# A change to a kernel

A Trainium2 kernel in Tile for eight cores. Each change is traced through the code before it is run; then its result is given, and at the end why.

## The inputs

From the reference program:

~~~python
kernel_name = 'mk_vit_tower_d1_tok_img1024_r4_007efb'
~~~

The reference program's inputs, by name, type and shape, before any split over the cores:

~~~text
x: bfloat16 [64, 3, 96, 96]
L0_tok_W: bfloat16 [256, 768]
L0_tok_b: bfloat16 [256]
L0_attn_g1: bfloat16 [256]
L0_attn_b1: bfloat16 [256]
L0_attn_Wa: bfloat16 [256, 256]
L0_attn_ba: bfloat16 [256]
L0_attn_Wb: bfloat16 [256, 256]
L0_attn_bb: bfloat16 [256]
L0_attn_Wc: bfloat16 [256, 256]
L0_attn_bc: bfloat16 [256]
L0_attn_g2: bfloat16 [256]
L0_attn_b2: bfloat16 [256]
L0_attn_W1: bfloat16 [256, 1024]
L0_attn_bm1: bfloat16 [1024]
L0_attn_W2: bfloat16 [1024, 256]
L0_attn_bm2: bfloat16 [256]
L0_ffn_w_q: bfloat16 [256, 2048]
L0_ffn_bn_gamma: bfloat16 [2048]
L0_ffn_bn_beta: bfloat16 [2048]
L0_ffn_keys: bfloat16 [8, 64, 2, 128]
L0_ffn_down_embed: bfloat16 [4096, 256]
L0_ffn_up_embed: bfloat16 [4096, 256]
~~~

## The kernel

This version passes the check below.

~~~python
import numpy as np
import ml_dtypes
import concourse.bass as bass
from concourse import mybir
from concourse.masks import make_identity
F32 = mybir.dt.float32
BF16 = mybir.dt.bfloat16
I32 = mybir.dt.int32
I16 = mybir.dt.int16
F16 = mybir.dt.float16
ALU = mybir.AluOpType
ACT = mybir.ActivationFunctionType
AX = mybir.AxisListType
EPS = 1e-5
WARM = [(None, 11), ("w", 8), ("tok", 14), ("y0", 16), ("y1", 16)]
T = 288
TS = [128, 128, 32]
TO = [0, 128, 256]
NT = 3
HALF = [[0], [1, 2]]
HN = [128, 160]
HO = [0, 128]
D = 256
GROUPS = [list(range(8))]
def input_shard_spec():
    return {"x": (("core_a", "core_b", "hbm"), None, None, None)}
def _pos():
    d = D // 2
    w = np.power(np.float64(10000.0), 2.0 * np.arange(d) / d).astype(np.float32)
    w = w.astype(np.float64)
    return np.stack([np.sin(w), np.cos(w)], axis=1).reshape(-1).astype(np.float32)
def kernel(tc, ins, outs):
    nc = tc.nc
    out = outs[0]
    pos = _pos()
    pos_hi = pos.astype(ml_dtypes.bfloat16)
    pos_lo = (pos - pos_hi.astype(np.float32)).astype(ml_dtypes.bfloat16)
    pos_t = nc.inline_tensor(np.stack([pos_hi, pos_lo]), name="posemb")
    def nosync(later, earlier):
        tc.add_manual_dep(later.ins, earlier.ins.name,
                          mybir.DependencyInfo(mybir.DependencyClass.NoSync, mybir.DependencyReason.DATA), reason="order")
    with tc.sbuf_pool(name="cst", bufs=1) as cst, tc.sbuf_pool(name="wk", bufs=2) as wk, \
            tc.psum_pool(name="ps", bufs=4) as ps, tc.psum_pool(name="pacc", bufs=1) as pacc:
        marks = {}
        def bank(dtype=F32):
            return ps.tile([128, 512 if dtype == F32 else 1024], dtype, tag="b", name="b", bufs=5)
        ely = tc.sbuf_pool(name="ely", bufs=1)
        el = ely.__enter__()
        X = el.tile([48, 3, 16, 96], BF16, name="X")
        Wt = el.tile([128, 2, 768], BF16, name="Wt")
        rows3 = cst.tile([128, D], BF16, name="rows3")
        bm2r = cst.tile([128, D], BF16, name="bm2r")
        V = cst.tile([128, 128], BF16, name="V")
        nc.vector.memset(rows3[:], 0.0)
        V2 = cst.tile([32, 128], BF16, name="V2")
        nc.gpsimd.memset(V[:], 0.0)
        x = ins["x"]
        def ldx(c, eng):
            eng.dma_start(out=X[:, c].rearrange("k p w -> k (p w)"),
                          in_=x[:, c, :, :].rearrange("n (h p) w -> n h (p w)", p=16))
        wsrc = ins["L0_tok_W"][:, :].rearrange("(a e) k -> e a k", a=2)
        ident = cst.tile([128, 128], BF16, name="identt")
        ldx(0, nc.sync)
        ldx(1, nc.scalar)
        ldx(2, nc.sync)
        nc.scalar.dma_start(out=Wt[:, 0], in_=wsrc[:, 0])
        nc.sync.dma_start(out=Wt[:, 1], in_=wsrc[:, 1])
        make_identity(nc, ident[:])
        nc.vector.memset(bm2r[:], 0.0)
        nc.scalar.dma_start(out=rows3[0:1, :], in_=ins["L0_tok_b"][:].rearrange("(o d) -> o d", o=1))
        nc.gpsimd.dma_start(out=rows3[1:3, :], in_=pos_t[:, :])
        nc.scalar.preload_act_table(ACT.Sigmoid)
        voff = {}
        rows = {0: 0, 1: 0}
        def ldv(nm, k, v=0):
            voff[nm] = rows[v]
            nc.sync.dma_start(out=(V, V2)[v][rows[v]:rows[v] + k, :], in_=ins[nm][:].rearrange("(a b) -> a b", b=128))
            rows[v] += k
        for nm in ("g1", "b1"):
            ldv("L0_attn_" + nm, 2)
        Wg = el.tile([128, 3, 2, D], BF16, name="Wg")
        for i, nm in enumerate(["a", "b", "c"]):
            nc.sync.dma_start(out=Wg[:, i], in_=ins["L0_attn_W" + nm][:, :].rearrange("(a p) e -> p a e", a=2))
            ldv("L0_attn_b" + nm, 2)
        W1 = el.tile([128, 2, 1024], BF16, name="W1")
        nc.sync.dma_start(out=W1[:], in_=ins["L0_attn_W1"][:, :].rearrange("(a p) e -> p a e", a=2))
        ldv("L0_attn_g2", 2)
        ldv("L0_attn_b2", 2)
        ldv("L0_attn_bm1", 8)
        nc.gpsimd.dma_start(out=bm2r[0:1, :], in_=ins["L0_attn_bm2"][:].rearrange("(o d) -> o d", o=1))
        W2 = el.tile([128, 8, D], BF16, name="W2")
        nc.sync.dma_start(out=W2[:], in_=ins["L0_attn_W2"][:, :].rearrange("(a p) e -> p a e", a=8))
        Wq = el.tile([128, 2, 2048], BF16, name="Wq")
        nc.sync.dma_start(out=Wq[:], in_=ins["L0_ffn_w_q"][:, :].rearrange("(a p) e -> p a e", a=2))
        ldv("L0_ffn_bn_gamma", 16, 1)
        ldv("L0_ffn_bn_beta", 16, 1)
        DT = cst.tile([128, 2, 4096], BF16, name="DT")
        for q in range(4):
            nc.sync.dma_start_transpose(out=DT[:, :, 1024 * q:1024 * q + 1024], in_=ins["L0_ffn_down_embed"][1024 * q:1024 * q + 1024, :])
        KT = cst.tile([128, 1024], BF16, name="KT")
        nc.sync.dma_start_transpose(out=KT[:], in_=ins["L0_ffn_keys"][:, :, :, :].rearrange("h k p d -> (h k p) d"))
        UP = cst.tile([128, 32, D], BF16, name="UP")
        for q in range(2):
            nc.sync.dma_start(out=UP[:, 16 * q:16 * q + 16], in_=ins["L0_ffn_up_embed"][:, :].rearrange("(p c) d -> p c d", c=32)[:, 16 * q:16 * q + 16])
        zer = cst.tile([128, D], BF16, name="zer")
        nc.vector.memset(zer[:], 0.0)
        ones = cst.tile([128, 128], BF16, name="ones")
        nc.vector.memset(ones[:], 1.0)
        nhalf = cst.tile([128, 4], F32, name="nhalf")
        nc.vector.memset(nhalf[:], -0.5)
        accb = [pacc.tile([128, 512], F32, name="acc%d" % t, tag="acc%d" % t) for t in range(2)]
        acc = [accb[0][:, 0:D], accb[1][:, 0:D], accb[1][:, D:2 * D]]
        Xp = el.tile([48, 3, 6, 256], BF16, name="Xp")
        WtT = el.tile([128, 6, D], BF16, name="WtT")
        XT = el.tile([128, 6, 64, 6], BF16, name="XT")
        nc.vector.memset(XT[:, :, 48:64].rearrange("p k n w -> p k (n w)"), 0.0)
        for c in range(3):
            nc.vector.tensor_copy(Xp[:, c].rearrange("k w (p q) -> k w p q", q=16), X[:, c].rearrange("k p (w q) -> k w p q", q=16))
            p = bank(BF16)
            for hf in range(2):
                for w in range(6):
                    o = (hf * 6 + w) * 48
                    nc.tensor.transpose(p[:, o:o + 48], Xp[:, c, w, hf * 128:hf * 128 + 128], ident[0:48, 0:48])
            dst = XT[:, c * 2:c * 2 + 2, 0:48].rearrange("p k n w -> p k w n")
            src = p[:, 0:576].rearrange("p (k w n) -> p k w n", k=2, w=6)
            if c == 1:
                nc.scalar.copy(dst, src)
            else:
                nc.vector.tensor_copy(dst, src)
        for a in range(2):
            p = bank(BF16)
            for c in range(3):
                for hf in range(2):
                    kk = c * 2 + hf
                    wtr = nc.tensor.transpose(p[:, kk * 128:kk * 128 + 128], Wt[:, a, hf * 384 + c:hf * 384 + 384:3], ident[:])
            nc.scalar.copy(WtT[:, :, a * 128:a * 128 + 128], p[:, 0:768].rearrange("p (k e) -> p k e", e=128))
        XTf = XT[:].rearrange("p k n w -> p k (n w)")
        hp0, hp1 = bank(), bank()
        hsrc = [hp0[:, 0:D], hp1[:, 0:D], hp1[:, D:2 * D]]
        tokmm = {}
        marks["w"] = wtr
        def tok(t, kk):
            if kk < 6:
                l, rr = XTf[:, kk, TO[t]:TO[t] + 128], WtT[:, kk, :]
            else:
                l, rr = ones[:], rows3[:]
            i = nc.tensor.matmul(hsrc[t], lhsT=l, rhs=rr, start=(kk == 0 and t < 2), stop=(kk == 6), skip_group_check=True)
            if kk == 0 and t == 2:
                nosync(i, tokmm[1])
            if kk == 0:
                tokmm[t] = i
            return i
        for kk in range(4):
            for t in range(NT):
                tok(t, kk)
        for t in range(NT):
            for kk in range(4, 7):
                marks["tok"] = tok(t, kk)
        VC = cst.tile([128, 32], F32, name="VC")
        vps = bank(BF16)
        nc.tensor.transpose(vps[:, 0:128], V[:], ident[:])
        nc.scalar.copy(VC[:], vps[:, 0:32])
        def col(nm, i):
            o = voff[nm] + i
            return VC[:, o:o + 1]
        def words(n, nm, step):
            w = cst.tile([128, n], F32, name=nm)
            nc.gpsimd.iota(w[:].bitcast(I32), pattern=[[0, n // 64], [step, 64]], base=0, channel_multiplier=0)
            return w
        KW = [[words(512, "kw%d%d" % (t, pp), 64 if pp == 0 else 1) for pp in range(2)] for t in range(2)]
        KW2 = [words(128, "kw2%d" % pp, 64 if pp == 0 else 1) for pp in range(2)]
        def hi(ap):
            return ap.bitcast(F16).rearrange("p (n two) -> p n two", two=2)[:, :, 1]
        def lo(ap):
            return ap.bitcast(I16).rearrange("p (n two) -> p n two", two=2)[:, :, 0]
        ident2 = cst.tile([128, 32], BF16, name="ident2")
        nc.gpsimd.memset(ident2[:], 0.0)
        for hg in range(4):
            nc.gpsimd.affine_select(out=ident2[:], in_=ident2[:], compare_op=ALU.not_equal, fill=1.0, base=-32 * hg,
                                    pattern=[[-1, 32]], channel_multiplier=1)
        mask4 = cst.tile([128, 4, 16], BF16, name="mask4")
        nc.gpsimd.memset(mask4[:], 0.0)
        for hg in range(4):
            nc.gpsimd.memset(mask4[32 * hg:32 * hg + 32, hg, :], 1.0)
        def stats(hf, srcs, name):
            ts = HALF[hf]
            mv = cst.tile([128, len(ts), 2], F32, name="%smv%d" % (name, hf))
            for i, t in enumerate(ts):
                st = wk.tile([128, 6], F32, name="bnst", tag="bnst", bufs=3)
                nc.vector.bn_stats(st[:], srcs[t])
                nc.vector.bn_aggr(mv[:, i, :], st[:])
            return mv
        def rstd(hf, mv, coefs, name):
            k = len(HALF[hf])
            ve = cst.tile([128, len(coefs), k], F32, name="%sve%d" % (name, hf))
            rs = cst.tile([128, len(coefs), k], F32, name="%srs%d" % (name, hf))
            for i, (mul, add) in enumerate(coefs):
                nc.vector.tensor_scalar(ve[:, i], mv[:, :, 1], float(mul), float(add), ALU.mult, ALU.add)
            marks[name + str(hf)] = nc.gpsimd.tensor_tensor(rs[:].rearrange("p a b -> p (a b)"), ve[:].rearrange("p a b -> p (a b)"),
                                    nhalf[:, 0:len(coefs) * k], ALU.pow)
            return rs
        def norm(hf, dst, srcs, mv, rs):
            for i, t in enumerate(HALF[hf]):
                nc.vector.tensor_scalar(dst[:, t], srcs[t], mv[:, i, 0:1], rs[:, i:i + 1], ALU.subtract, ALU.mult)
        def transp(hf, xh, dst, g=None, b=None):
            p = bank()
            n = HN[hf]
            first = None
            for c in range(2):
                for t in HALF[hf]:
                    o = c * n + TO[t] - HO[hf]
                    i = nc.tensor.matmul(p[:, o:o + TS[t]], lhsT=xh[:, t, c * 128:c * 128 + 128], rhs=ident[:, 0:TS[t]], start=True, stop=True, skip_group_check=True)
                    first = first or i
            sl = slice(HO[hf], HO[hf] + n)
            if g is None:
                nc.scalar.copy(dst[:, 0, sl], p[:, 0:n])
                nc.vector.tensor_copy(dst[:, 1, sl], p[:, n:2 * n])
                return first
            else:
                nc.scalar.activation(dst[:, 0, sl], p[:, 0:n], ACT.Identity, bias=col(b, 0), scale=col(g, 0))
                nc.vector.tensor_scalar(dst[:, 1, sl], p[:, n:2 * n], col(g, 1), col(b, 1), ALU.mult, ALU.add)
        class Chain:
            def __init__(self):
                self.last = None
            def mm(self, *a, **k):
                i = nc.tensor.matmul(*a, skip_group_check=True, **k)
                if self.last is not None and k["start"]:
                    nosync(i, self.last)
                self.last = i
                return i
        def biasmm(ch, dst, nm, i, n):
            rr = voff[nm] + i
            ch.mm(dst, lhsT=V[:], rhs=ident[:, rr:rr + 1].broadcast_to((128, n)), start=True, stop=False)
        xh = el.tile([128, NT, D], BF16, name="xh")
        x1 = el.tile([128, NT, D], BF16, name="x1")
        hb = el.tile([128, NT, D], BF16, name="hb")
        hT = el.tile([128, 2, T], BF16, name="hT")
        yT = el.tile([128, 2, 384], BF16, name="yT")
        nc.gpsimd.memset(yT[:, :, T:384], 0.0)
        stt = [el.tile([128, 2, HN[hf]], BF16, name="stt%d" % hf) for hf in range(2)]
        xh2 = el.tile([128, NT, D], BF16, name="xh2")
        h2T = el.tile([128, 2, T], BF16, name="h2T")
        gT = el.tile([128, 8, 384], BF16, name="gT")
        nc.gpsimd.memset(gT[:, :, T:384], 0.0)
        xh3 = el.tile([128, NT, D], BF16, name="xh3")
        x4T = cst.tile([128, 2, T], BF16, name="x4T")
        accl = {}
        def amm(t, o0, o1, lhsT, rhs, start=False, stop=False, m=128):
            return nc.tensor.matmul(acc[t][0:m, o0:o1], lhsT=lhsT, rhs=rhs, start=start, stop=stop, skip_group_check=True)
        def ln1(hf):
            mv = stats(hf, hsrc, "l1")
            rs = rstd(hf, mv, [(1.0 + EPS, EPS * EPS), (1.0, EPS)], "r1")
            norm(hf, xh, hsrc, mv, rs[:, 0])
            transp(hf, xh, hT, "L0_attn_g1", "L0_attn_b1")
            return mv, rs
        def ln1_rest(hf, mv, rs):
            norm(hf, x1, hsrc, mv, rs[:, 1])
            for t in HALF[hf]:
                nc.scalar.copy(hb[:, t], hsrc[t])
                i = amm(t, 0, D, ident[:], x1[:, t], start=(t < 2))
                if t == 2:
                    nosync(i, accl[1])
                accl[t] = i
        sig_i = []
        def ssm(hf, lnr):
            n = HN[hf]
            sl = slice(HO[hf], HO[hf] + n)
            gt = []
            for gi, (nm, fn) in enumerate([("L0_attn_ba", ACT.Sigmoid), ("L0_attn_bb", ACT.Tanh), ("L0_attn_bc", ACT.Sigmoid)]):
                p = bank()
                ch = Chain()
                for ec in range(2):
                    dst = p[:, ec * n:ec * n + n]
                    biasmm(ch, dst, nm, ec, n)
                    for k in range(2):
                        ch.mm(dst, lhsT=Wg[:, gi, k, ec * 128:ec * 128 + 128], rhs=hT[:, k, sl], start=False, stop=(k == 1))
                g = el.tile([128, 2, n], F32 if gi < 2 else BF16, name="g%d%d" % (hf, gi))
                sig_i.append(nc.scalar.activation(g[:].rearrange("p a b -> p (a b)"), p[:, 0:2 * n], fn))
                gt.append(g)
            ga, gb, gc = gt
            nu = el.tile([128, 2, n], F32, name="nu%d" % hf)
            nc.vector.scalar_tensor_tensor(nu[:], ga[:], 1.0, gb[:], ALU.subtract, ALU.mult)
            for s0 in range(0, T, 36):
                if HO[hf] <= s0 < HO[hf] + n:
                    nc.vector.memset(ga[:, :, s0 - HO[hf]], 0.0)
            for ec in range(2):
                init = 0.0 if hf == 0 else stt[0][:, ec, HN[0] - 1:HN[0]]
                nc.vector.tensor_tensor_scan(stt[hf][:, ec], ga[:, ec], nu[:, ec], init, ALU.mult, ALU.subtract)
            nc.vector.tensor_tensor(yT[:, :, sl], gc[:], stt[hf][:], ALU.mult)
            ln1_rest(hf, *lnr)
            for t in HALF[hf]:
                for c in range(2):
                    marks["y%d" % hf] = amm(t, c * 128, c * 128 + 128, yT[:, c, TO[t]:TO[t] + 128], ident[:], stop=(c == 1))
        def ln2(hf):
            mv = stats(hf, acc, "l2")
            rs = rstd(hf, mv, [(1.0, EPS)], "r2")
            norm(hf, xh2, acc, mv, rs[:, 0])
            transp(hf, xh2, h2T, "L0_attn_g2", "L0_attn_b2")
        gel_i = []
        def mlp(hf):
            n = HN[hf]
            sl = slice(HO[hf], HO[hf] + n)
            per = 512 // n
            for t in HALF[hf]:
                amm(t, 0, D, ident[:], hb[:, t])
                amm(t, 0, D, ones[:], bm2r[:])
            for h0 in range(0, 8, per):
                hs = range(h0, min(8, h0 + per))
                p = bank()
                ch = Chain()
                for hc in hs:
                    dst = p[:, (hc - h0) * n:(hc - h0) * n + n]
                    biasmm(ch, dst, "L0_attn_bm1", hc, n)
                    for k in range(2):
                        ch.mm(dst, lhsT=W1[:, k, hc * 128:hc * 128 + 128], rhs=h2T[:, k, sl], start=False, stop=(k == 1))
                gl = nc.scalar.activation(gT[:, h0:h0 + len(hs), sl], p[:, 0:len(hs) * n].rearrange("p (h n) -> p h n", n=n), ACT.Gelu)
                nosync(gl, gpl)
                gel_i.append(gl)
            for hc in range(8):
                for t in HALF[hf]:
                    amm(t, 0, D, gT[:, hc, TO[t]:TO[t] + 128], W2[:, hc, :], stop=(hc == 7))
        def ln3(hf):
            mv = stats(hf, acc, "l3")
            rs = rstd(hf, mv, [(1.0, EPS)], "r3")
            norm(hf, xh3, acc, mv, rs[:, 0])
            return transp(hf, xh3, x4T)
        qT = cst.tile([128, 16, T], BF16, name="qT")
        bst = cst.tile([128, 2, 16, 6], F32, name="bst")
        qch = Chain()
        def query(hf):
            n = HN[hf]
            sl = slice(HO[hf], HO[hf] + n)
            per = 512 // n
            for j0 in range(0, 16, per):
                js = range(j0, min(16, j0 + per))
                p = bank()
                ch = qch
                for j in js:
                    dst = p[:, (j - j0) * n:(j - j0) * n + n]
                    for k in range(2):
                        ch.mm(dst, lhsT=Wq[:, k, j * 128:j * 128 + 128], rhs=x4T[:, k, sl], start=(k == 0), stop=(k == 1))
                for j in js:
                    nc.vector.bn_stats(bst[:, hf, j, :], p[:, (j - j0) * n:(j - j0) * n + n])
                nc.scalar.copy(qT[:, j0:j0 + len(js), sl], p[:, 0:len(js) * n].rearrange("p (h n) -> p h n", n=n))
        H = cst.tile([128, 32, T], BF16, name="H")
        DTv = DT[:].rearrange("d k (p c) -> d k c p", c=32)
        def hidden(hf, c0, c1, after):
            n = HN[hf]
            sl = slice(HO[hf], HO[hf] + n)
            per = 512 // n
            for a0 in range(c0, c1, per):
                cs = range(a0, min(c1, a0 + per))
                p = bank()
                ch = Chain()
                for c in cs:
                    for k in range(2):
                        ch.mm(p[:, (c - a0) * n:(c - a0) * n + n], lhsT=DTv[:, k, c], rhs=x4T[:, k, sl], start=(k == 0), stop=(k == 1))
                i = nc.scalar.activation(H[:, a0:a0 + len(cs), sl], p[:, 0:len(cs) * n].rearrange("p (h n) -> p h n", n=n), ACT.Gelu_apprx_tanh)
                nosync(i, after)
                hid_i.append(i)
        bv = bst[:].rearrange("p h j (two s) -> p h j two s", two=2)
        part = []
        loc = cst.tile([128, 2, 16], F32, name="loc")
        def partial(hf):
            w = HN[hf] / 2.0
            me, m2 = bv[:, hf, :, :, 1], bv[:, hf, :, :, 2]
            tm = cst.tile([128, 16, 2], F32, name="tm%d" % hf)
            s2 = cst.tile([128, 16], F32, name="s2%d" % hf)
            s3 = cst.tile([128, 16], F32, name="s3%d" % hf)
            lc = cst.tile([128, 2, 16], F32, name="lc%d" % hf) if hf == 0 else loc
            nc.vector.tensor_tensor(tm[:], me, me, ALU.mult)
            nc.vector.tensor_tensor(s2[:], m2[:, :, 0], m2[:, :, 1], ALU.add)
            nc.vector.tensor_tensor(s3[:], me[:, :, 0], me[:, :, 1], ALU.add)
            nc.vector.tensor_tensor(tm[:, :, 0], tm[:, :, 0], tm[:, :, 1], ALU.add)
            if hf == 1:
                nc.vector.tensor_tensor(s2[:], s2[:], part[0][:, 1], ALU.add)
                nc.vector.scalar_tensor_tensor(lc[:, 0], s3[:], w, part[0][:, 0], ALU.mult, ALU.add)
            else:
                nc.vector.tensor_scalar(lc[:, 0], s3[:], w, None, ALU.mult)
            nc.vector.scalar_tensor_tensor(lc[:, 1], tm[:, :, 0], w, s2[:], ALU.mult, ALU.add)
            part.append(lc)
        for hf in range(2):
            ssm(hf, ln1(hf))
        gpl = nc.scalar.preload_act_table(ACT.Gelu)
        for i in sig_i:
            nosync(gpl, i)
        ln2(0)
        mlp(0)
        ln2(1)
        ln3(0)
        mlp(1)
        g11a = nc.scalar.preload_act_table(ACT.Gelu_apprx_tanh)
        for i in gel_i:
            nosync(g11a, i)
        query(0)
        nosync(ln3(1), qch.last)
        partial(0)
        query(1)
        partial(1)
        hid_i = []
        hidden(0, 0, 32, g11a)
        spl = nc.scalar.preload_act_table(ACT.Sqrt)
        for i in hid_i:
            nosync(spl, i)
        VC2 = cst.tile([128, 32], F32, name="VC2")
        vps2 = bank(BF16)
        nc.tensor.transpose(vps2[:, 0:32], V2[:], ident[0:32, 0:32])
        nc.scalar.copy(VC2[:], vps2[:, 0:32])
        wp = pacc.tile([128, 512], F32, name="warm", tag="warm")
        for after, cnt in WARM:
            for i in range(cnt):
                w = nc.tensor.matmul(wp[:, 0:D], lhsT=zer[:, 0:128], rhs=zer[:], start=True, stop=True, skip_group_check=True)
                if after:
                    nosync(w, marks[after])
        iotaC = cst.tile([128, 32, 32], I16, name="iotaC")
        nc.gpsimd.iota(iotaC[:], pattern=[[1, 32], [0, 32]], base=0, channel_multiplier=0)
        iotaP = cst.tile([128, 128, 32], BF16, name="iotaP")
        for q in range(4):
            nc.gpsimd.iota(iotaP[:, 32 * q:32 * q + 32], pattern=[[1, 32], [0, 32]], base=32 * q, channel_multiplier=0,
                           allow_small_or_imprecise_dtypes=True)
        allst = cst.tile([128, 8, 32], F32, name="allst")
        tc.hold_ready_signals(GROUPS, marks["r31"].ins)
        with tc.collective(replica_groups=GROUPS, shared_outs=[allst[:]], sems=1) as cc:
            (recv,) = cc.sems
            cc.remote_dma_broadcast_einops(allst[:], loc[:].rearrange("p a b -> p (a b)"), remote_sem=recv, repeat="R p f -> S p R f")
            cc.wait_inc(recv, 16, acquire=[allst[:]])
        NTOT = 8.0 * T
        tot = cst.tile([128, 2, 16], F32, name="tot")
        nc.vector.tensor_reduce(tot[:].rearrange("p a b -> p (a b)"), allst[:].rearrange("p r f -> p f r"), AX.X, ALU.add)
        msq = cst.tile([128, 16], F32, name="msq")
        nc.vector.scalar_tensor_tensor(msq[:], tot[:, 0], -1.0 / (NTOT * NTOT), tot[:, 0], ALU.mult, ALU.mult)
        var = cst.tile([128, 16], F32, name="var")
        nc.vector.scalar_tensor_tensor(var[:], tot[:, 1], 1.0 / NTOT, msq[:], ALU.mult, ALU.add)
        nc.vector.tensor_scalar(var[:], var[:], 0.0, EPS, ALU.max, ALU.add)
        sd = cst.tile([128, 16], F32, name="sd")
        sq_i = nc.scalar.activation(sd[:], var[:], ACT.Sqrt)
        nosync(sq_i, spl)
        g11 = nc.scalar.preload_act_table(ACT.Gelu_apprx_tanh)
        nosync(g11, sq_i)
        rs = cst.tile([128, 16], F32, name="rsq")
        nc.vector.reciprocal(rs[:], sd[:])
        scl = cst.tile([128, 16], F32, name="scl")
        g0, b0 = voff["L0_ffn_bn_gamma"], voff["L0_ffn_bn_beta"]
        nc.vector.tensor_tensor(scl[:], rs[:], VC2[:, g0:g0 + 16], ALU.mult)
        KTs = cst.tile([128, 16, 64], BF16, name="KTs")
        KTv = KT[:].rearrange("d (h k p) -> d p h k", h=8, p=2)
        shf = cst.tile([128, 16], F32, name="shf")
        shb = cst.tile([128, 16], BF16, name="shb")
        nc.vector.scalar_tensor_tensor(shf[:], tot[:, 0], -1.0 / NTOT, scl[:], ALU.mult, ALU.mult)
        nc.vector.tensor_tensor(shb[:], shf[:], VC2[:, b0:b0 + 16], ALU.add)
        for pp in range(2):
            nc.vector.tensor_tensor(KTs[:, pp * 8:pp * 8 + 8], KTv[:, pp], scl[:, pp * 8:pp * 8 + 8].unsqueeze(2).broadcast_to((128, 8, 64)), ALU.mult)
        ely.__exit__(None, None, None)
        late = tc.sbuf_pool(name="late", bufs=1, reuse_waits="tile")
        lt = late.__enter__()
        def sim(dst, j, tsl, n):
            nc.tensor.matmul(dst, lhsT=qT[:, j, tsl], rhs=KTs[:, j, :], start=True, stop=False, skip_group_check=True)
            nc.tensor.matmul(dst, lhsT=shb[:, j:j + 1].broadcast_to((128, n)), rhs=KTv[:, j // 8, j % 8], start=False, stop=True, skip_group_check=True)
        def sims(t):
            tsl = slice(TO[t], TO[t] + TS[t])
            kw = KW[t] if t < 2 else KW2
            if t < 2:
                for pp in range(2):
                    p = bank()
                    for h in range(8):
                        sim(p[:, h * 64:h * 64 + 64], pp * 8 + h, tsl, 128)
                    nc.scalar.copy(hi(kw[pp][:]), p[:])
            else:
                p = bank()
                for hg in range(4):
                    for pp in range(2):
                        for hh in range(2):
                            o = (pp * 2 + hh) * 64
                            sim(p[32 * hg:32 * hg + 32, o:o + 64], pp * 8 + hg * 2 + hh, tsl, 32)
                for pp in range(2):
                    nc.scalar.copy(hi(kw[pp][:]), p[:, pp * 128:pp * 128 + 128])
        def topk(t):
            nh = 8 if t < 2 else 2
            kw = KW[t] if t < 2 else KW2
            VV = wk.tile([128, 2, nh, 8], F32, name="VV", tag="VV%d" % nh)
            for pp in range(2):
                for h in range(nh):
                    nc.vector.max(VV[:, pp, h, :], kw[pp][:, h * 64:h * 64 + 64])
            S = wk.tile([128, nh * 28], F32, name="S", tag="S%d" % nh)
            def grid(half, op):
                dst = half(S[:]).rearrange("p (h c) -> p h c", c=28)
                vx = half(VV[:, 0].rearrange("p h k -> p (h k)")).rearrange("p (h k) -> p h k", k=8)
                vy = half(VV[:, 1].rearrange("p h k -> p (h k)")).rearrange("p (h k) -> p h k", k=8)
                nc.vector.tensor_tensor(dst[:, :, 0:16].rearrange("p h (a b) -> p h a b", a=2),
                                        vx[:, :, 0:2].unsqueeze(3).broadcast_to((128, nh, 2, 8)),
                                        vy[:, :, 0:8].unsqueeze(2).broadcast_to((128, nh, 2, 8)), op)
                nc.vector.tensor_tensor(dst[:, :, 16:28].rearrange("p h (a b) -> p h a b", a=6),
                                        vx[:, :, 2:8].unsqueeze(3).broadcast_to((128, nh, 6, 2)),
                                        vy[:, :, 0:2].unsqueeze(2).broadcast_to((128, nh, 6, 2)), op)
            grid(lo, ALU.bitwise_or)
            grid(hi, ALU.add)
            R = wk.tile([128, nh * 8], F32, name="R", tag="R%d" % nh)
            for h in range(nh):
                nc.vector.max(R[:, h * 8:h * 8 + 8], S[:, h * 28:h * 28 + 28])
            P3 = wk.tile([128, 3, nh * 8], BF16, name="P3", tag="P3%d" % nh)
            ex = wk.tile([128, nh, 8], F32, name="ex", tag="ex%d" % nh)
            Rh = hi(R[:]).rearrange("p (h k) -> p h k", k=8)
            nc.vector.tensor_tensor(ex[:], Rh, Rh[:, :, 0:1].broadcast_to((128, nh, 8)), ALU.subtract)
            th = nc.scalar.activation(ex[:], ex[:], ACT.Tanh, scale=0.5)
            nosync(th, g11)
            PC = wk.tile([128, 2, nh * 8], I16, name="PC", tag="PC%d" % nh)
            nc.vector.tensor_scalar(PC[:, 0], lo(R[:]), 5, None, ALU.logical_shift_right)
            nc.vector.tensor_scalar(PC[:, 1], lo(R[:]), 31, None, ALU.bitwise_and)
            nc.gpsimd.tensor_copy(P3[:, 0:2], PC[:])
            nc.vector.tensor_scalar(ex[:], ex[:], -1.0, 1.0, ALU.mult, ALU.add)
            nc.vector.reciprocal(ex[:], ex[:])
            sm = wk.tile([128, nh], F32, name="sm", tag="sm%d" % nh)
            nc.vector.tensor_reduce(sm[:], ex[:], AX.X, ALU.add)
            nc.vector.tensor_scalar(sm[:], sm[:], -4.0, None, ALU.add)
            nc.vector.reciprocal(sm[:], sm[:])
            nc.vector.scalar_tensor_tensor(P3[:, 2].rearrange("p (h k) -> p h k", k=8), ex[:], -0.5,
                                           sm[:].unsqueeze(2).broadcast_to((128, nh, 8)), ALU.add, ALU.mult)
            if t == 2:
                Pz = wk.tile([128, 3, 4, 16], BF16, name="Pz", tag="Pz")
                nc.vector.tensor_tensor(Pz[:], P3[:].unsqueeze(2).broadcast_to((128, 3, 4, 16)),
                                        mask4[:].unsqueeze(1).broadcast_to((128, 3, 4, 16)), ALU.mult)
                P3 = Pz[:].rearrange("p a b c -> p a (b c)")
            else:
                P3 = P3[:]
            return P3
        def transpose(t, P3):
            npr = TS[t] // 2
            p = bank()
            for g in range(2):
                for q in range(3):
                    rhs = ident[:, 64 * g:64 * g + 64] if t < 2 else ident2[:, 16 * g:16 * g + 16]
                    nc.tensor.matmul(p[64 * g:64 * g + 64, q * npr:q * npr + npr], lhsT=P3[:, q, :], rhs=rhs, start=True, stop=True, skip_group_check=True)
            PT = wk.tile([128, 3, npr], BF16, name="PT", tag="PT%d" % npr)
            nc.scalar.copy(PT[:].rearrange("p a b -> p (a b)"), p[:, 0:3 * npr])
            PI = wk.tile([128, npr], I16, name="PI", tag="PI%d" % npr)
            nc.scalar.copy(PI[:], p[:, npr:2 * npr])
            PT = (PT, PI)
            return PT
        prevb = []
        def spread(t, PP, GH):
            PT, PI = PP
            npr = TS[t] // 2
            for u0 in range(0, npr, 32):
                n = min(32, npr - u0)
                A = lt.tile([128, 128, 32], BF16, name="A", tag="A", bufs=2)
                B0 = lt.tile([128, 32, 32], I16, name="B0", tag="B0", bufs=2)
                B1 = lt.tile([128, 32, 32], BF16, name="B1", tag="B1", bufs=2)
                usl = slice(u0, u0 + n)
                nc.vector.tensor_tensor(A[:, :, 0:n], PT[:, 0, usl].unsqueeze(1).broadcast_to((128, 128, n)), iotaP[:, :, 0:n], ALU.is_equal)
                b0 = nc.gpsimd.tensor_tensor(B0[:, :, 0:n], PI[:, usl].unsqueeze(1).broadcast_to((128, 32, n)), iotaC[:, 0:32, 0:n], ALU.is_equal)
                if prevb:
                    nosync(b0, prevb[-1])
                b1 = nc.gpsimd.tensor_tensor(B1[:, :, 0:n].bitcast(I16), B0[:, :, 0:n], PT[:, 2, usl].bitcast(I16).unsqueeze(1).broadcast_to((128, 32, n)), ALU.mult)
                prevb.append(b1)
                for v0 in range(0, n, 16):
                    gps = [bank(), bank()]
                    for v in range(v0, v0 + 16):
                        for g in range(2):
                            nc.tensor.matmul(gps[g][:, (v - v0) * 32:(v - v0) * 32 + 32], lhsT=A[64 * g:64 * g + 64, :, v], rhs=B1[64 * g:64 * g + 64, :, v], start=True, stop=True, skip_group_check=True)
                    for g in range(2):
                        o = g * npr + u0 + v0
                        Gs = wk.tile([128, 32, 16], BF16, name="Gs", tag="Gs", bufs=4)
                        nc.scalar.copy(Gs[:], gps[g][:].rearrange("p (u c) -> p c u", c=32))
                        nc.vector.tensor_tensor(GH[:, :, o:o + 16], Gs[:], H[:, :, TO[t] + o:TO[t] + o + 16], ALU.mult)
        def finish(t, GH):
            n = TS[t]
            for c in range(32):
                amm(t, 0, D, GH[:, c, 0:n], UP[:, c, :], stop=(c == 31), m=n)
            ob = wk.tile([128, D], BF16, name="ob", tag="ob")
            nc.scalar.copy(ob[0:n], acc[t][0:n])
            every = lt.tile([128, 8, D], BF16, name="every", tag="every%d" % t, bufs=1)
            with tc.collective(replica_groups=GROUPS, shared_outs=[every[0:n]], sems=1) as cc:
                (recv,) = cc.sems
                cc.remote_dma_broadcast_einops(every[0:n], ob[0:n], remote_sem=recv, repeat="R p f -> S p R f")
                cc.wait_inc(recv, 16, acquire=[every[0:n]])
            of = out[:, :, :].rearrange("n s d -> (n s) d").rearrange("(r k) d -> k r d", r=8)
            nc.sync.dma_start(out=of[TO[t]:TO[t] + n], in_=every[0:n])
        GHs = [lt.tile([128, 32, TS[t]], BF16, name="GH%d" % t, tag="GH%d" % t) for t in range(NT)]
        for t in (0, 2, 1):
            sims(t)
        P30 = topk(0)
        PT0 = transpose(0, P30)
        P31 = topk(1)
        hidden(1, 0, 32, g11)
        PT1 = transpose(1, P31)
        spread(0, PT0, GHs[0])
        P32 = topk(2)
        PT2 = transpose(2, P32)
        spread(1, PT1, GHs[1])
        spread(2, PT2, GHs[2])
        finish(0, GHs[0])
        finish(1, GHs[1])
        finish(2, GHs[2])
        late.__exit__(None, None, None)
~~~

## The check

Each version is built for the chip and then run in the instruction-level simulator with its race detector on. The run must end, and the outputs must be finite and agree with the reference within bounds. A version can fail by a data race, a semaphore race, a deadlock, NaN or inf, wrong values, a read of memory that it has not written, or a refusal by the build. The simulator fills memory that was never written with NaN and refuses most reads of bytes that still belong to an earlier tile. Tile gives a tile its slot at its first write; tiles of one tag take their slots in the order in which the code first writes them, while other ready work may be reordered; a deadlock over slots is found when the kernel is built. The race detector takes semaphore waits and drains, with what follows from them, as order. Queue order serves between TensorE's matmuls and transposes, except in the row-tile case below; on another engine it does not order a compute instruction's write after an earlier compute instruction's read, whatever the distance. It also counts as data races, when nothing orders them, two engines on one PSUM bank and 32-partition quadrant, reads included; two matmuls from different row tiles of one tiling mode into one bank and quadrant; and two Pool instructions in which different Q7 cores both read or both write the same 16 partitions, the cores being counted from each operand's start partition. A wait on an engine's compute instruction covers its earlier compute instructions. Most reads of SBUF or PSUM bytes last written under another tensor's name are refused, padding included.

## Change 1, to the kernel above

~~~diff
--- before.py
+++ after.py
@@ -106,7 +106,7 @@
         nc.vector.memset(zer[:], 0.0)
         ones = cst.tile([128, 128], BF16, name="ones")
         nc.vector.memset(ones[:], 1.0)
-        nhalf = cst.tile([128, 4], F32, name="nhalf")
+        nhalf = cst.tile([128, 16], F32, name="nhalf")
         nc.vector.memset(nhalf[:], -0.5)
         accb = [pacc.tile([128, 512], F32, name="acc%d" % t, tag="acc%d" % t) for t in range(2)]
         acc = [accb[0][:, 0:D], accb[1][:, 0:D], accb[1][:, D:2 * D]]
@@ -160,6 +160,8 @@
         vps = bank(BF16)
         nc.tensor.transpose(vps[:, 0:128], V[:], ident[:])
         nc.scalar.copy(VC[:], vps[:, 0:32])
+        g1 = VC[:, voff["L0_attn_g1"]:voff["L0_attn_g1"] + 2]
+        nc.vector.tensor_scalar(g1, g1, float((1.0 + EPS) ** -0.5), None, ALU.mult)
         def col(nm, i):
             o = voff[nm] + i
             return VC[:, o:o + 1]
@@ -190,14 +192,10 @@
                 nc.vector.bn_stats(st[:], srcs[t])
                 nc.vector.bn_aggr(mv[:, i, :], st[:])
             return mv
-        def rstd(hf, mv, coefs, name):
-            k = len(HALF[hf])
-            ve = cst.tile([128, len(coefs), k], F32, name="%sve%d" % (name, hf))
-            rs = cst.tile([128, len(coefs), k], F32, name="%srs%d" % (name, hf))
-            for i, (mul, add) in enumerate(coefs):
-                nc.vector.tensor_scalar(ve[:, i], mv[:, :, 1], float(mul), float(add), ALU.mult, ALU.add)
-            marks[name + str(hf)] = nc.gpsimd.tensor_tensor(rs[:].rearrange("p a b -> p (a b)"), ve[:].rearrange("p a b -> p (a b)"),
-                                    nhalf[:, 0:len(coefs) * k], ALU.pow)
+        def rstd(hf, mv, eps, name):
+            rs = cst.tile([128, len(eps), len(HALF[hf])], F32, name="%srs%d" % (name, hf))
+            for i, e in enumerate(eps):
+                marks[name + str(hf)] = nc.gpsimd.scalar_tensor_tensor(rs[:, i], mv[:, :, 1], float(e), nhalf[:, 0:len(HALF[hf])], ALU.add, ALU.pow)
             return rs
         def norm(hf, dst, srcs, mv, rs):
             for i, t in enumerate(HALF[hf]):
@@ -249,7 +247,7 @@
             return nc.tensor.matmul(acc[t][0:m, o0:o1], lhsT=lhsT, rhs=rhs, start=start, stop=stop, skip_group_check=True)
         def ln1(hf):
             mv = stats(hf, hsrc, "l1")
-            rs = rstd(hf, mv, [(1.0 + EPS, EPS * EPS), (1.0, EPS)], "r1")
+            rs = rstd(hf, mv, [EPS * EPS / (1.0 + EPS), EPS], "r1")
             norm(hf, xh, hsrc, mv, rs[:, 0])
             transp(hf, xh, hT, "L0_attn_g1", "L0_attn_b1")
             return mv, rs
@@ -293,7 +291,7 @@
                     marks["y%d" % hf] = amm(t, c * 128, c * 128 + 128, yT[:, c, TO[t]:TO[t] + 128], ident[:], stop=(c == 1))
         def ln2(hf):
             mv = stats(hf, acc, "l2")
-            rs = rstd(hf, mv, [(1.0, EPS)], "r2")
+            rs = rstd(hf, mv, [EPS], "r2")
             norm(hf, xh2, acc, mv, rs[:, 0])
             transp(hf, xh2, h2T, "L0_attn_g2", "L0_attn_b2")
         gel_i = []
@@ -321,7 +319,7 @@
                     amm(t, 0, D, gT[:, hc, TO[t]:TO[t] + 128], W2[:, hc, :], stop=(hc == 7))
         def ln3(hf):
             mv = stats(hf, acc, "l3")
-            rs = rstd(hf, mv, [(1.0, EPS)], "r3")
+            rs = rstd(hf, mv, [EPS], "r3")
             norm(hf, xh3, acc, mv, rs[:, 0])
             return transp(hf, xh3, x4T)
         qT = cst.tile([128, 16, T], BF16, name="qT")
@@ -399,9 +397,7 @@
         partial(1)
         hid_i = []
         hidden(0, 0, 32, g11a)
-        spl = nc.scalar.preload_act_table(ACT.Sqrt)
-        for i in hid_i:
-            nosync(spl, i)
+        hidden(1, 0, 32, g11a)
         VC2 = cst.tile([128, 32], F32, name="VC2")
         vps2 = bank(BF16)
         nc.tensor.transpose(vps2[:, 0:32], V2[:], ident[0:32, 0:32])
@@ -431,14 +427,9 @@
         nc.vector.scalar_tensor_tensor(msq[:], tot[:, 0], -1.0 / (NTOT * NTOT), tot[:, 0], ALU.mult, ALU.mult)
         var = cst.tile([128, 16], F32, name="var")
         nc.vector.scalar_tensor_tensor(var[:], tot[:, 1], 1.0 / NTOT, msq[:], ALU.mult, ALU.add)
-        nc.vector.tensor_scalar(var[:], var[:], 0.0, EPS, ALU.max, ALU.add)
-        sd = cst.tile([128, 16], F32, name="sd")
-        sq_i = nc.scalar.activation(sd[:], var[:], ACT.Sqrt)
-        nosync(sq_i, spl)
-        g11 = nc.scalar.preload_act_table(ACT.Gelu_apprx_tanh)
-        nosync(g11, sq_i)
+        nc.vector.tensor_scalar(var[:], var[:], 0.0, None, ALU.max)
         rs = cst.tile([128, 16], F32, name="rsq")
-        nc.vector.reciprocal(rs[:], sd[:])
+        nc.gpsimd.scalar_tensor_tensor(rs[:], var[:], EPS, nhalf[:], ALU.add, ALU.pow)
         scl = cst.tile([128, 16], F32, name="scl")
         g0, b0 = voff["L0_ffn_bn_gamma"], voff["L0_ffn_bn_beta"]
         nc.vector.tensor_tensor(scl[:], rs[:], VC2[:, g0:g0 + 16], ALU.mult)
@@ -502,7 +493,7 @@
             Rh = hi(R[:]).rearrange("p (h k) -> p h k", k=8)
             nc.vector.tensor_tensor(ex[:], Rh, Rh[:, :, 0:1].broadcast_to((128, nh, 8)), ALU.subtract)
             th = nc.scalar.activation(ex[:], ex[:], ACT.Tanh, scale=0.5)
-            nosync(th, g11)
+            nosync(th, g11a)
             PC = wk.tile([128, 2, nh * 8], I16, name="PC", tag="PC%d" % nh)
             nc.vector.tensor_scalar(PC[:, 0], lo(R[:]), 5, None, ALU.logical_shift_right)
             nc.vector.tensor_scalar(PC[:, 1], lo(R[:]), 31, None, ALU.bitwise_and)
@@ -581,7 +572,6 @@
         P30 = topk(0)
         PT0 = transpose(0, P30)
         P31 = topk(1)
-        hidden(1, 0, 32, g11)
         PT1 = transpose(1, P31)
         spread(0, PT0, GHs[0])
         P32 = topk(2)
~~~

### Trace

1. The hunks, in order.
- `nhalf` grows from [128, 4] to [128, 16] fp32.
- After `VC` is copied from PSUM, a Vector `tensor_scalar` scales the two g1 columns of `VC` in place.
- `rstd` loses the `ve` tiles. A Pool `scalar_tensor_tensor` per eps writes `rs[:, i]`.
- The `ln1`, `ln2` and `ln3` calls pass eps lists.
- The Sqrt preload `spl` goes, and `hidden(1, 0, 32, g11a)` moves to just after `hidden(0, ...)`.
- In the batch norm, `sd`, the Sqrt activation, `g11` and the Vector reciprocal go. A Pool `scalar_tensor_tensor` writes `rsq`.
- `topk` orders its Tanh after `g11a`.
- The old `hidden(1, 0, 32, g11)` is removed.

2. `nhalf`: `nc.vector.memset(nhalf[:], -0.5)` covers all 16 columns under the same name. The readers take 1 or 2 columns in `rstd` and 16 in the batch norm, so no read leaves the written bytes. The tile grows by 48 bytes per partition, while the `ve` tiles and `sd` disappear. No space question remains.

3. The g1 scaling. `voff["L0_attn_g1"]` is 0, because g1 is the first `ldv` call with v=0. The slice is `VC[:, 0:2]`, which `nc.scalar.copy(VC[:], vps[:, 0:32])` writes in full. `V` was zeroed before its rows were loaded, so no column holds unwritten memory. Does another reader want the unscaled g1? `col("L0_attn_g1", ...)` occurs only in `transp` as called from `ln1`, and `biasmm` reads `V`, not `VC`. Does a reader of `VC` run early? Both `col` readers are traced after the scaling, so Tile gives them a dependency on it, and the scaling itself depends on the ScalarE copy. Input and output are the identical access pattern, not a partial overlap. The Python name `g1` is not rebound to anything a later line relies on.

4. Algebra of `ln1`. The old first coefficient gave ((1+EPS)·var + EPS²)^-0.5. Factoring gives (1+EPS)^-0.5 · (var + EPS²/(1+EPS))^-0.5. The second factor is the new `rs[:, 0]` with eps `EPS * EPS / (1.0 + EPS)`, and the first sits in g1. The bias b1 is added after the product and must not be scaled; it is columns 2 and 3, outside 0:2. The Vector half of `transp` uses `col(g, 1)`, which is column 1 and scaled too. `x1` uses `rs[:, 1]` with eps EPS, as the old (1.0, EPS) did. The values agree to rounding.

5. Shapes in `rstd`. For hf=0, `HALF[0]` has one tile: `rs` is [128, 2, 1], `rs[:, 0]` is [128, 1], `mv[:, :, 1]` is [128, 1] and `nhalf[:, 0:1]` is [128, 1]. For hf=1, k=2: `mv[:, :, 1]` is [128, 2] with a step of 2 elements, the output is [128, 2] and `nhalf[:, 0:2]` matches. For `ln2` and `ln3` the list has one entry, so the loop runs once. The form is (in0 op0 scalar) op1 in1, hence (var + e)^(-0.5). This is the right operand order for pow: the base is the first operand, as in the removed `tensor_tensor(rs, ve, nhalf, ALU.pow)`.

6. Is the new instruction legal on Pool? All operands are SBUF fp32 tiles starting at partition 0, and the scalar is an immediate. The Trainium skill's PSUM page forbids GpSimd a PSUM operand; `mv`, `nhalf`, `var` and `rs` all come from `cst`, an SBUF pool. The removed line already ran pow on Pool with two tensor inputs. Whether the builder accepts the fused form there is not stated by the Trainium skill; nothing printed refuses it. This remains a residual risk.

7. Pool against Pool. With two eps values, two Pool instructions read the same `mv` and write different columns of `rs`. Do different Q7 cores meet on the same 16 partitions? Every operand starts at partition 0, so core k touches partitions 16k to 16k+15 in both, and no crossing occurs. The `norm` readers on Vector depend on the Pool writes through Tile.

8. `marks["r31"]`: for `ln3(1)` the key is "r3" + "1" and the loop assigns it once. `tc.hold_ready_signals(GROUPS, marks["r31"].ins)` still receives a Pool instruction, traced earlier. The mark is an ordinary SBUF op with no dependency on the collective, so no cycle arises there.

9. `hidden(1)` moved. It reads `x4T[:, :, 128:288]`, which `ln3(1)` writes and which is traced before `query(1)`. `DT` is loaded much earlier. It writes `H[:, :, 128:288]`, disjoint from `hidden(0)`. With n=160, per=3: the first trip covers c=0..2 (480 columns, inside a 512-column bank), a middle trip covers 15..17, and the last covers c=30, 31 (320 columns). That is 11 banks of tag "b" with 5 slots; each is freed after its activation, which depends only on its matmuls and on `g11a`. `g11a` follows only `gel_i`. Nothing there waits on a later tile of the tag, so slot turnover proceeds. `H` lies in `cst`, not in the late pool, so `ely.__exit__` does not matter to it.

10. Left-over names. `spl`, `g11`, `sq_i` and `sd` have no remaining use: the nosync lines naming them went with their hunks, and `topk` names `g11a`. `hid_i = []` still precedes both `hidden` calls. With Sqrt gone, the last explicit preload is Gelu_apprx_tanh, the one the Tanh followed before as well; no other set is preloaded afterwards.

11. Batch norm. `var` is clamped with `ALU.max` at 0, then (var + EPS)^-0.5 gives the old 1/sqrt(max(var,0)+EPS). All tiles are [128, 16]. The base is at least 1e-5, so pow yields no inf or NaN. The chain `var` (Vector), `rsq` (Pool), `scl` (Vector) is tile-tracked, and Pool reads after the collective's acquire only through `tot` and `var`. Its wait on Vector forms no loop, since nothing Vector needs for `var` comes from a later Pool instruction.

12. Weighing. The riskiest new access is the Pool `scalar_tensor_tensor` with pow. Its data sources close by `nhalf`'s full memset and by `cst` residence, leaving only builder acceptance open. The g1 fold closes by the factoring in step 4, and the moved `hidden(1)` by `x4T` being written in `ln3(1)`. The forecast is a pass, with a build refusal as the leading alternative.

Verdict before the run: it passes the check (chance of passing: 86 in 100).

### Result

The version was refused by the build.

~~~text
ValueError: I-318: Engine Pool is invalid for TensorScalarPtr instruction. Must be DVE. A scalar_tensor_tensor runs only on the Vector engine (DVE), and the compiler refuses the program. Use nc.vector.scalar_tensor_tensor
~~~

## Trying a fix

The build refuses a TensorScalarPtr instruction on Pool: `scalar_tensor_tensor` exists only on DVE. Change 1 issues it through `nc.gpsimd` at two places: the `marks[...]` line of `rstd`, which `ln1`, `ln2` and `ln3` reach, and the `rsq` line of the batch norm. Both are the same slip. Step 6 left acceptance open, but the verdict took it for granted. A repair has to split add from pow. Vector can add eps, and a Pool `tensor_tensor` with `ALU.pow`, the form which the passing kernel already builds, can raise the sum to -0.5. Moving the fused form to Vector would rest on pow there, which no printed line uses, and would make `marks["r31"]` a Vector instruction. The g1 fold, the single table and the moved `hidden(1)` stay.

~~~diff
--- before.py
+++ after.py
@@ -195,6 +195,9 @@
         def rstd(hf, mv, eps, name):
             rs = cst.tile([128, len(eps), len(HALF[hf])], F32, name="%srs%d" % (name, hf))
+            ve = cst.tile([128, len(eps), len(HALF[hf])], F32, name="%sve%d" % (name, hf))
             for i, e in enumerate(eps):
-                marks[name + str(hf)] = nc.gpsimd.scalar_tensor_tensor(rs[:, i], mv[:, :, 1], float(e), nhalf[:, 0:len(HALF[hf])], ALU.add, ALU.pow)
+                nc.vector.tensor_scalar(ve[:, i], mv[:, :, 1], float(e), None, ALU.add)
+            marks[name + str(hf)] = nc.gpsimd.tensor_tensor(rs[:].rearrange("p a b -> p (a b)"), ve[:].rearrange("p a b -> p (a b)"),
+                                    nhalf[:, 0:len(eps) * len(HALF[hf])], ALU.pow)
             return rs
         def norm(hf, dst, srcs, mv, rs):
@@ -428,7 +431,7 @@
         var = cst.tile([128, 16], F32, name="var")
         nc.vector.scalar_tensor_tensor(var[:], tot[:, 1], 1.0 / NTOT, msq[:], ALU.mult, ALU.add)
-        nc.vector.tensor_scalar(var[:], var[:], 0.0, None, ALU.max)
+        nc.vector.tensor_scalar(var[:], var[:], 0.0, EPS, ALU.max, ALU.add)
         rs = cst.tile([128, 16], F32, name="rsq")
-        nc.gpsimd.scalar_tensor_tensor(rs[:], var[:], EPS, nhalf[:], ALU.add, ALU.pow)
+        nc.gpsimd.tensor_tensor(rs[:], var[:], nhalf[:], ALU.pow)
         scl = cst.tile([128, 16], F32, name="scl")
         g0, b0 = voff["L0_ffn_bn_gamma"], voff["L0_ffn_bn_beta"]
~~~

No Pool `scalar_tensor_tensor` remains, and both pow lines take the accepted `tensor_tensor` form with equal shapes: at most 4 columns in `rstd`, 16 in the batch norm. The `ve` tiles return at their former size, so space is close to the passing kernel's. The mark for `r31` is again one Pool instruction. What remains is a fault that the refusal hid, such as slot order around the moved `hidden(1)`; its tiles wait only on earlier work, so that weighs little. Chance of passing: 90 in 100.

The patched version was refused by the build.

~~~text
(TensorTensor: I-1230)Source Kernel "test_kernel:timed_kernel"File "kernel.py",line 544 [ERROR] [NCC_EBIR039] Integer operation is_equal with dtype int16 not supported on Pool engine - This operation/dtype combination is not supported on Pool engine. Bitwise ops (and, or, xor, not) are only supported on DVE for 32-bit integers. abs_value_int is a unary op and not valid for TensorTensor.
~~~

### A second try, on top of the first

The first fault is gone: no `scalar_tensor_tensor` on Pool is named any more. Another refusal, which it hid, now shows: a TensorTensor at line 544 uses `is_equal` with int16 on Pool. One printed line fits, `b0` in `spread`, which compares `PI` with `iotaC` through `nc.gpsimd`, all int16. No hunk of change 1 touches it. A repair needs a form that the build takes. The `A` line beside it compares bf16 on Vector; `PT[:, 1]` holds the same integers 0 to 31 as `PI`, exact in bf16, and `iotaP[:, 0:32]` holds 0 to 31. The int16 product on Pool is likely exposed to the same kind of refusal, so it becomes a bf16 product on Vector. `PI` and `iotaC` then have no reader and go.

~~~diff
--- before.py
+++ after.py
@@ -412,6 +412,4 @@
                 if after:
                     nosync(w, marks[after])
-        iotaC = cst.tile([128, 32, 32], I16, name="iotaC")
-        nc.gpsimd.iota(iotaC[:], pattern=[[1, 32], [0, 32]], base=0, channel_multiplier=0)
         iotaP = cst.tile([128, 128, 32], BF16, name="iotaP")
         for q in range(4):
@@ -527,23 +525,19 @@
             PT = wk.tile([128, 3, npr], BF16, name="PT", tag="PT%d" % npr)
             nc.scalar.copy(PT[:].rearrange("p a b -> p (a b)"), p[:, 0:3 * npr])
-            PI = wk.tile([128, npr], I16, name="PI", tag="PI%d" % npr)
-            nc.scalar.copy(PI[:], p[:, npr:2 * npr])
-            PT = (PT, PI)
             return PT
         prevb = []
-        def spread(t, PP, GH):
-            PT, PI = PP
+        def spread(t, PT, GH):
             npr = TS[t] // 2
             for u0 in range(0, npr, 32):
                 n = min(32, npr - u0)
                 A = lt.tile([128, 128, 32], BF16, name="A", tag="A", bufs=2)
-                B0 = lt.tile([128, 32, 32], I16, name="B0", tag="B0", bufs=2)
+                B0 = lt.tile([128, 32, 32], BF16, name="B0", tag="B0", bufs=2)
                 B1 = lt.tile([128, 32, 32], BF16, name="B1", tag="B1", bufs=2)
                 usl = slice(u0, u0 + n)
                 nc.vector.tensor_tensor(A[:, :, 0:n], PT[:, 0, usl].unsqueeze(1).broadcast_to((128, 128, n)), iotaP[:, :, 0:n], ALU.is_equal)
-                b0 = nc.gpsimd.tensor_tensor(B0[:, :, 0:n], PI[:, usl].unsqueeze(1).broadcast_to((128, 32, n)), iotaC[:, 0:32, 0:n], ALU.is_equal)
+                b0 = nc.vector.tensor_tensor(B0[:, :, 0:n], PT[:, 1, usl].unsqueeze(1).broadcast_to((128, 32, n)), iotaP[:, 0:32, 0:n], ALU.is_equal)
                 if prevb:
                     nosync(b0, prevb[-1])
-                b1 = nc.gpsimd.tensor_tensor(B1[:, :, 0:n].bitcast(I16), B0[:, :, 0:n], PT[:, 2, usl].bitcast(I16).unsqueeze(1).broadcast_to((128, 32, n)), ALU.mult)
+                b1 = nc.vector.tensor_tensor(B1[:, :, 0:n], B0[:, :, 0:n], PT[:, 2, usl].unsqueeze(1).broadcast_to((128, 32, n)), ALU.mult)
                 prevb.append(b1)
                 for v0 in range(0, n, 16):
~~~

The comparison takes the dtype and engine of the `A` line, and 0 or 1 times a bf16 weight is exact, so `B1` keeps its values. Space shrinks by `iotaC` and `PI`. Both new instructions and their order edge lie on Vector and wait only on earlier tiles, so no slot cycle is expected. Another refusal hidden behind this one, such as a Pool int16 copy, or a fault in the moved `hidden(1)`, remains possible. Chance of passing: 80 in 100.

The patched version passed the check.

The build and the simulated check now accept the patched version, which was not run on a chip. The patch cures both faults for the check. It gives up the add-and-pow fusion and moves the comparison and product of `spread` from Pool to Vector. The int16 product was never refused, so no run shows that `b1` had to move. The comparison changed both its engine and its dtype, so the run does not tell which of the two changes was needed. "the verdict took it for granted" is false: step 12 kept builder acceptance open.

## Why change 1 failed

The deciding rule comes from the build: a `scalar_tensor_tensor` runs on the Vector engine alone, so shapes, operands and values play no part. In the first kernel a Vector `tensor_scalar` did the multiply and add of `rstd` and a Pool `tensor_tensor` the pow, and the batch norm kept to Vector and ScalarE.

The second refusal has a rule of its own, as its message puts it for this TensorTensor: integer `is_equal` with dtype int16 is not supported on Pool. The `b0` line of `spread` breaks it, and the passing first kernel holds the same line. The shown messages do not explain why that line was accepted there. The passing run shows that the bf16 comparison on Vector is accepted.

On a chip. The build refuses this version, so no program exists and nothing reaches a chip.

The trace in hindsight. Step 6 fell short. It asked the right question but left it as a residual risk, resting on "nothing printed refuses it" and "The removed line already ran pow on Pool with two tensor inputs". The legality of `tensor_tensor` with `ALU.pow` is no evidence for `scalar_tensor_tensor`, a different instruction.

The printed code gave a warning: every `scalar_tensor_tensor` in the first kernel is a `nc.vector` call, in `ssm`, `partial`, the batch norm and `topk`. That alone does not prove the rule, but it left the new form unproven. Step 12 named the right instruction as the risk and then forecast a pass.

The second refusal could not be foreseen from the change: no hunk touches the `b0` line, and the first kernel passes with it. Step 11's "through `tot` and `var`" holds as a chain of dependencies; the new Pool instruction itself reads `var` and `nhalf`. The g1 factoring of step 4 and the 11 trips of step 9 recount correctly, and the patched version passes with both parts in place.

To carry over. When a change issues an instruction on an engine where the kernel did not issue it before, check that this exact instruction is allowed there. A `tensor_tensor` with the same ALU operation on Pool says nothing about `scalar_tensor_tensor`, which the build accepts only on Vector. The dtype belongs to the same check: a `tensor_tensor` that Pool takes for fp32 pow can be refused for int16 `is_equal`.
